# A change to a kernel

A Trainium2 kernel in raw Bass. Each change is traced through the code before it is run; then its result is given, and at the end why.

## The inputs

The reference program's inputs, by name, type and shape:

~~~text
x: float32 [4, 512, 256]
ctx_1024: float32 [4, 512, 256]
g_xattn: float32 [1]
g_ffn: float32 [1]
L0_ffn_gate_w: float32 [16, 256]
L0_ffn_up_w: float32 [16, 1024, 256]
L0_ffn_up_b: float32 [16, 1024]
L0_ffn_gw: float32 [16, 1024, 256]
L0_ffn_gb: float32 [16, 1024]
L0_ffn_down_w: float32 [16, 256, 1024]
L0_ffn_down_b: float32 [16, 256]
L0_ffn_sh_gate_w: float32 [512, 256]
L0_ffn_sh_up_w: float32 [512, 256]
L0_ffn_sh_down_w: float32 [256, 512]
~~~

## The kernel

This version passes the check below. Parts that the changes do not touch are left out, as marked.

~~~python
import concourse.bass as bass
from concourse import mybir
from contextlib import ExitStack
# ... lines 4 to 9 stand in the diff
B, S, D = 4, 512, 256
ST = S // P
NT = B * ST
KC = D // P
NK = 32
W = S // NK
CELL = W + 1
# ... lines 17 to 25 stand in the diff
E_, CAP, F = 16, 256, 1024
FT = F // P
SH = 512
SF = SH // P
NTOK = B * S
HROW = D + E_
SEG = 8
SEGT = NTOK // SEG
def prepare_distances(nc, h):
    ctx = ExitStack()
    with ctx:
        sb = lambda name, shape, dt=F32: ctx.enter_context(nc.sbuf_tensor(name, shape, dt))
        sem = lambda name: ctx.enter_context(nc.semaphore(name))
        X = h["X"]
        C = h["C"]
        ident = h["ident"]
        XN = sb("XN", [P, NT, D])
        CT = sb("CT", [P, KC, B, S])
        XT = sb("XT", [P, KC, B, S])
        XSQ = sb("XSQ", [P, KC, B, S])
        junk = sb("junkA", [P, D])
# ... lines 47 to 50 left out
        bbrow = sb("bbrow", [1, B, S])
        ones = sb("onesA", [P, P])
        d2 = sb("d2", [P, B, S])
        root = sb("root", [P, B, S])
        half_inv = sb("half_inv", [P, B, S])
        dt_ = [sb(f"dt{i}", [P, P, CELL]) for i in range(2)]
        bcol = sb("bcol", [P, 1])
        pidx = sb("pidx", [P, 2], I32)
# ... lines 59 to 71 left out
        block = ctx.enter_context(nc.Block())
        dd = h["dd"]
        @block.sync
        def _(sp):
            sp.dma_start(C[:, :, :], h["ctx"].rearrange("b (t p) d -> p (b t) d", p=P)).then_inc(c_in, 16)
            sp.wait_ge(zero_ready, 1)
            sp.dma_start(dd[:, 0:PAD, :], zpad[:, :].rearrange("p (r c) -> p r c", c=CELL)).then_inc(pad_out, 16)
            sp.dma_start(dd[:, PAD + S:DROWS, :], zpad[:, :].rearrange("p (r c) -> p r c", c=CELL)).then_inc(pad_out, 16)
            for it in range(ST):
                sp.wait_ge(w_evA, 2 * (it + 1))
                sp.wait_ge(w_evD, 2 * (it + 1))
                sp.dma_start(dd[:, PAD + it * P:PAD + (it + 1) * P, :], dt_[it % 2][:, :, :]).then_inc(d_out[it % 2], 16)
            sp.wait_ge(d_out0, 32)
            sp.wait_ge(d_out1, 32)
            sp.wait_ge(pad_out, 32)
        @block.gpsimd
        def _(pool):
            nc.gpsimd.memset(ident[:, :], 0.0).then_inc(pch, 1)
            pool.wait_ge(pch, 1)
            nc.gpsimd.affine_select(out=ident[:, :], in_=ident[:, :], compare_op=ALU.not_equal, fill=1.0, base=0,
                                    pattern=[[-1, P]], channel_multiplier=1).then_inc(ident_ready, 1)
            nc.gpsimd.memset(ones[:, :], 1.0).then_inc(ones_ready, 1)
            nc.gpsimd.memset(zpad[:, :], 0.0).then_inc(zero_ready, 1)
            nc.gpsimd.iota(pidx[:, 0:1], pattern=[[0, 1]], base=0, channel_multiplier=1).then_inc(pidx_ready, 1)
        @block.scalar
        def _(act):
            act.dma_start(X[:, :, :], h["x"].rearrange("b (t p) d -> p (b t) d", p=P)).then_inc(x_in, 16)
            act.wait_ge(c_in, 16)
            for i in range(NT):
                nc.scalar.activation(junk[:, :], C[:, i, :], ACT.Square, accum_out=aa[:, i:i + 1]).then_inc(ach, 1)
# ... lines 102 to 104 left out
            for g in range(KC * B):
                act.wait_ge(c_T, g + 1)
                nc.scalar.activation(CT[:, g % KC, g // KC, :], bank[g % 4][:, :], ACT.Copy, scale=-2.0).then_inc(c_Te, 1)
# ... lines 108 to 110 left out
            for it in range(ST):
# ... lines 112 to 116 left out
                for g in (0, 2):
# ... lines 118 to 120 left out
                    nc.scalar.activation(dt_[it % 2][:, :, 1 + 4 * g:5 + 4 * g].rearrange("p i w -> p w i"),
                                         bank[g][:, :].rearrange("p (w i) -> p w i", w=4), ACT.Copy).then_inc(w_evA, 1)
        @block.vector
        def _(dve):
            n = [0]
            def link(ins):
                n[0] += 1
                ins.then_inc(vch, 1)
                dve.wait_ge(vch, n[0])
            nc.vector.memset(lnhalf[:, :], -0.6931471805599453)
            dve.wait_ge(pidx_ready, 1)
# ... lines 132 to 137 stand in the diff
                last = nc.vector.bn_stats(bnst[:, i, :], X[:, i, :])
            link(last)
            for i in range(NT):
                last = nc.vector.bn_aggr(mv[:, i, :], bnst[:, i, :])
            link(last)
            nc.vector.tensor_scalar(out=sd[:, 0, :], in0=mv[:, :, 1], scalar1=EPS, scalar2=None, op0=ALU.add).then_inc(var_ready, 1)
            dve.wait_ge(root_ready, 1)
            dve.wait_ge(var_ready, 1)
            link(nc.vector.reciprocal(sd[:, 2, :], sd[:, 1, :]))
            link(nc.vector.tensor_tensor(out=sd[:, 3, :], in0=sd[:, 0, :], in1=sd[:, 2, :], op=ALU.mult))
            link(nc.vector.tensor_tensor(out=sd[:, 2, :], in0=sd[:, 3, :], in1=sd[:, 1, :], op=ALU.add))
            link(nc.vector.tensor_scalar(out=sd[:, 3, :], in0=sd[:, 2, :], scalar1=0.5, scalar2=None, op0=ALU.mult))
            link(nc.vector.reciprocal(sd[:, 2, :], sd[:, 3, :]))
            for i in range(NT):
                nc.vector.tensor_scalar(out=XN[:, i, :], in0=X[:, i, :], scalar1=mv[:, i, 0:1], scalar2=sd[:, 2, i:i + 1],
                                        op0=ALU.subtract, op1=ALU.mult).then_inc(xn_ready, 1)
# ... lines 154 to 159 left out
            for it in range(ST):
                if it:
                    dve.wait_ge(w_T, 4 * it)
                for b in range(B):
                    dve.wait_ge(d_done, 4 * it + b + 1)
                    nc.vector.tensor_scalar(out=d2[:, b, :], in0=bank[4 + b][:, :], scalar1=aa[:, b * ST + it:b * ST + it + 1],
                                            scalar2=TINY, op0=ALU.add, op1=ALU.max).then_inc(d_evac, 1)
# ... lines 167 to 171 left out
                nc.vector.tensor_tensor(out=root[:, :, :], in0=root[:, :, :], in1=XSQ[:, 0, :, :], op=ALU.add).then_inc(newton, 1)
# ... lines 173 to 181 left out
        def _(pe):
# ... lines 183 to 191 left out
            for g in range(KC * B):
                pe.wait_ge(xn_ready, (g // KC + 1) * ST)
                if g >= 4:
                    pe.wait_ge(x_Te, g - 3)
                for t in range(ST):
                    last = nc.tensor.transpose(bank[4 + g % 4][:, t * P:(t + 1) * P],
                                               XN[:, (g // KC) * ST + t, (g % KC) * P:(g % KC + 1) * P], ident[:, :])
# ... lines 199 to 208 left out
            for it in range(ST):
# ... lines 210 to 220 left out
                rv = root[:, :, :].rearrange("p b (k w) -> p (b k) w", w=W)
                for w in range(W):
                    last = nc.tensor.transpose(bank[w // 4][:, (w % 4) * P:(w % 4 + 1) * P], rv[:, :, w], ident[:, :])
                    if w % 4 == 3:
                        last.then_inc(w_T, 1)
def accumulate_costs(nc, h):
    ctx = ExitStack()
# ... lines 228 to 493 stand in the diff
        sb = lambda name, shape, dt=F32: ctx.enter_context(nc.sbuf_tensor(name, shape, dt))
        sem = lambda name: ctx.enter_context(nc.semaphore(name))
        X, ident, ids = h["X"], h["ident"], h["ids"]
        H = sb("H", [P, NT, D])
        HT = sb("HT", [P, KC, NTOK])
        bnst = sb("bnstR", [P, NT, 6])
        mv = sb("mvR", [P, NT, 2])
        sd = sb("sdR", [P, 4, NT])
        gw = sb("gwR", [E_, D])
        gz = sb("gz", [P, KC, SEG, P])
        swn = sb("swn", [P, 2, SF, D])
        sdn = sb("sdn", [P, KC, SH])
        swT = sb("swT", [P, 2, KC, SH])
        sdT = sb("sdT", [P, SF, D])
        sil = sb("sil", [P, 2, 512])
        hid = sb("hid", [P, 2, SF, 512])
        sout = sb("sout", [P, 2, 2 * D])
        score = sb("score", [P, SEGT])
        scT = sb("scT", [P, 2, P])
        junk = sb("junkR", [P, SEGT])
        T = sb("T", [P, 8])
        bit = sb("bit", [P, 1], I32)
# ... lines 516 to 521 left out
        posi = sb("posi", [P, 3, 2 * P], I32)
# ... lines 523 to 537 left out
        s_done, s_ready, c_ready, t_done = sem("s_doneR"), sem("s_readyR"), sem("c_readyR"), sem("t_doneR")
# ... lines 539 to 547 left out
        block = ctx.enter_context(nc.Block())
        @block.sync
        def _(sp):
# ... lines 551 to 568 left out
        def _(pool):
            nc.gpsimd.iota(iot[:, :], pattern=[[1, P]], base=0, channel_multiplier=0).then_inc(pch, 1)
            nc.gpsimd.iota(posi[:, 2, 0:1], pattern=[[0, 1]], base=0, channel_multiplier=1).then_inc(pch, 1)
            nc.gpsimd.memset(gz[:, :, :, :], 0.0).then_inc(pch, 1)
            nc.gpsimd.memset(zero[:, :], 0.0).then_inc(pch, 1)
            nc.gpsimd.iota(bit[:, :], pattern=[[0, 1]], base=1 << ROUNDS, channel_multiplier=0).then_inc(pch, 1)
            nc.gpsimd.memset(T[:, :], 0.0).then_inc(pch, 1)
        @block.scalar
        def _(act):
# ... lines 578 to 592 left out
            for g in range(6):
                act.wait_ge(sw_T, g + 1)
                dst = swT[:, g // 2, g % 2, :] if g < 4 else sdT[:, 2 * (g - 4):2 * (g - 4) + 2, :].rearrange("p f d -> p (f d)")
# ... lines 596 to 610 left out
        def _(dve):
            n = [0]
            def link(ins):
                n[0] += 1
                ins.then_inc(vch, 1)
                dve.wait_ge(vch, n[0])
# ... lines 617 to 652 left out
            with dve.Fori(0, ROUNDS) as r:
# ... lines 654 to 658 left out
                nc.vector.tensor_scalar(out=junk[:, :], in0=score[:, :], scalar1=T[:, 1:2], scalar2=0.0, op0=ALU.is_ge, op1=ALU.add,
                                        accum_out=cnt[:, 0:1]).then_inc(t_done, 1)
# ... lines 661 to 666 left out
            nc.vector.tensor_scalar(out=gt[:, :], in0=score[:, :], scalar1=T[:, 0:1], scalar2=0.0, op0=ALU.is_gt, op1=ALU.add,
                                    accum_out=cnt[:, 0:1])
            nc.vector.tensor_scalar(out=eq[:, :], in0=score[:, :], scalar1=T[:, 0:1], scalar2=0.0, op0=ALU.is_equal, op1=ALU.add,
                                    accum_out=cnt[:, 1:2]).then_inc(t_done, 1)
# ... lines 671 to 722 left out
        def _(pe):
# ... lines 724 to 773 left out
            for g in range(6):
                if g >= 2:
                    pe.wait_ge(sw_Te, g - 1)
                for t in range(4):
                    if g < 4:
                        src = swn[:, g // 2, t, (g % 2) * P:(g % 2 + 1) * P]
                    else:
                        src = sdn[:, t % 2, (2 * (g - 4) + t // 2) * P:(2 * (g - 4) + t // 2 + 1) * P]
# ... lines 782 to 806 left out
def run_experts(nc, h):
    ctx = ExitStack()
    with ctx:
        sb = lambda name, shape, dt=F32: ctx.enter_context(nc.sbuf_tensor(name, shape, dt))
        sem = lambda name: ctx.enter_context(nc.semaphore(name))
        two = lambda name: [sem(f"{name}{i}") for i in range(2)]
        ident, ids = h["ident"], h["ids"]
# ... lines 814 to 824 left out
        tr = [ctx.enter_context(nc.psum_tensor(f"tr{i}", [P, 512], F32)) for i in range(3)]
# ... lines 826 to 833 left out
        block = ctx.enter_context(nc.Block())
        NG = 13
        uses = [5, 4, 4]
        WU, WG, WD = 0, FT * D, 2 * FT * D
# ... lines 838 to 846 left out
        def _(sp):
            sp.dma_start(bn[:, 0, :], h["up_b"].rearrange("e (t p) -> (e t) p", p=P)).then_inc(bn_in, 16)
            sp.dma_start(bn[:, 1, :], h["gb"].rearrange("e (t p) -> (e t) p", p=P)).then_inc(bn_in, 16)
            def load(n, k):
                    e = n * 2 + k
                    sp.dma_start(wn[k][:, WU:WG].rearrange("p (o t d) -> p o t d", o=1, t=FT), up_w[:, one(e), :, :]).then_inc(w_in[k], 16)
                    sp.dma_start(wn[k][:, WG:WD].rearrange("p (o t d) -> p o t d", o=1, t=FT), gw[:, one(e), :, :]).then_inc(w_in[k], 16)
                    sp.dma_start(wn[k][:, WD:].rearrange("p (o t f) -> p o t f", o=1, t=KC), dw[:, one(e), :, :]).then_inc(w_in[k], 16)
                    sp.dma_start(db[k][:, :].rearrange("p (o d) -> p o d", o=1), dbv[:, one(e), :]).then_inc(w_in[k], 16)
            for k in range(2):
                load(0, k)
            with sp.Fori(1, PAIRS) as n:
                for k in range(2):
                    sp.wait_ge(tr_done[2], n * 8 + (4 * k - 4))
                    sp.wait_ge(ou[k], n)
                    load(n, k)
        @block.gpsimd
        def _(pool):
# ... lines 865 to 890 left out
        def sources(q, k):
            if q < 8:
                m, kc, hf = q // 4, (q % 4) // 2, q % 2
                base = (WU, WG)[m]
# ... lines 895 to 906 left out
        def _(pe):
# ... lines 908 to 955 left out
        def _(act):
            def take(n, k):
                for q in range(0, NG, 3):
                    act.wait_ge(tr_done[0], n * 10 + (k * 5 + q // 3 + 1))
                    ins = nc.scalar.activation(target(q, k), tr[0][:, :], ACT.Copy)
# ... lines 961 to 983 left out
        def _(dve):
# ... lines 985 to 989 left out
            def hidden(n, k, e):
                for ft in range(FT):
                    dve.wait_ge(s_rdy, n * (2 * FT) + (k * FT + ft + 1))
                    dve.wait_ge(u_done, n * (2 * FT) + (k * FT + ft + 1))
                    col = bass.ds(e * FT + ft, 1) if not isinstance(e, int) else slice(e * FT + ft, e * FT + ft + 1)
                    nc.vector.scalar_tensor_tensor(out=hid[:, ft, :], in0=ups[ft % 2][:, :], scalar=bT[:, 0, col], in1=sil[:, ft % 2, :],
                                                   op0=ALU.add, op1=ALU.mult).then_inc(h_rdy, 1)
            def output(n, k, e):
                dve.wait_ge(o_done, n * 2 + (k + 1))
                dve.wait_ge(so_free[k], n + 1)
                for f in range(2):
                    nc.vector.tensor_tensor(out=tmp[:, f, :], in0=ops[:, f, :], in1=db[k][:, :], op=ALU.add).then_inc(t_rdy, 1)
                dve.wait_ge(t_rdy, n * 4 + (2 * k + 2))
                for f in range(2):
                    col = bass.ds(e + D, 1) if not isinstance(e, int) else slice(e + D, e + D + 1)
# ... lines 1005 to 1022 left out
def finish(nc, h):
    ctx = ExitStack()
    with ctx:
        sem = lambda name: ctx.enter_context(nc.semaphore(name))
        X, tg = h["X"], h["tg"]
        acc = ctx.enter_context(nc.sbuf_tensor("accF", [P, NT, D], F32))
        acc_in = [sem(f"acc_inF{b}") for b in range(B)]
        sums, stored = sem("sumsF"), sem("storedF")
        block = ctx.enter_context(nc.Block())
        av = h["accum"].rearrange("(t p) d -> p t d", p=P)
        ov = h["out"].rearrange("b (t p) d -> p (b t) d", p=P)
        @block.sync
        def _(sp):
            for b in range(B):
                sp.dma_start(acc[:, b * ST:(b + 1) * ST, :], av[:, b * ST:(b + 1) * ST, :]).then_inc(acc_in[b], 16)
            for b in range(B):
                sp.wait_ge(sums, b + 1)
                sp.dma_start(ov[:, b * ST:(b + 1) * ST, :], X[:, b * ST:(b + 1) * ST, :]).then_inc(stored, 16)
            sp.wait_ge(stored, 16 * B)
        @block.vector
        def _(dve):
            for b in range(B):
                dve.wait_ge(acc_in[b], 16)
                r = slice(b * ST, (b + 1) * ST)
                nc.vector.scalar_tensor_tensor(out=X[:, r, :], in0=acc[:, r, :], scalar=tg[:, 1:2], in1=X[:, r, :],
                                               op0=ALU.mult, op1=ALU.add).then_inc(sums, 1)
def build(nc, x, ctx_rows, g_xattn, g_ffn, gate_w, up_w, up_b, gw, gb, down_w, down_b, sh_gate_w, sh_up_w, sh_down_w, out):
    dram = lambda name, shape, dt=F32: nc.dram_tensor(name, shape, dt, kind="Internal").ap()
# ... lines 1051 to 1057 stand in the diff
    with ctx:
# ... lines 1059 to 1065 stand in the diff
        h["ids"] = sb("ids", [P, 2 * E_], I32)
        with ExitStack() as attend:
# ... lines 1068 to 1074 stand in the diff
        route(nc, h)
        run_experts(nc, h)
        finish(nc, h)
_INS = ['x', 'ctx_1024', 'g_xattn', 'g_ffn', 'L0_ffn_gate_w', 'L0_ffn_up_w', 'L0_ffn_up_b', 'L0_ffn_gw', 'L0_ffn_gb',
        'L0_ffn_down_w', 'L0_ffn_down_b', 'L0_ffn_sh_gate_w', 'L0_ffn_sh_up_w', 'L0_ffn_sh_down_w']
_OUT = (B, S, D)
def kernel(**inputs):
# ... lines 1082 to 1094 left out
~~~

## The check

Each version is built for the chip and then run in the instruction-level simulator with its race detector on. The run must end, and the outputs must be finite and agree with the reference within bounds. A version can fail by a data race, a semaphore race, a deadlock, NaN or inf, wrong values, a read of memory that it has not written, or a refusal by the build. The simulator fills memory that was never written with NaN and refuses most reads of bytes that still belong to an earlier tile.

## Change 1, to the kernel above

~~~diff
--- before.py
+++ after.py
@@ -4,6 +4,7 @@
 F32 = mybir.dt.float32
 BF16 = mybir.dt.bfloat16
 I32 = mybir.dt.int32
+F16 = mybir.dt.float16
 ALU = mybir.AluOpType
 ACT = mybir.ActivationFunctionType
 P = 128
@@ -17,9 +18,9 @@
 PAD = 32
 STEPS = S + NK
 HALF = 16
-LOOPS = STEPS // (2 * HALF)
+RING = 2 * HALF
+CHUNKS = STEPS // RING
 DROWS = PAD + S + NK
-MROW = 2 * W + 4
 BIG = 1e30
 EPS = 1e-5
 TINY = 1e-18
@@ -132,6 +133,8 @@
             link(nc.vector.tensor_scalar(out=pidx[:, 1:2], in0=pidx[:, 0:1], scalar1=NK - 1, scalar2=None, op0=ALU.bitwise_and))
             link(nc.vector.tensor_scalar(out=bcol[:, 0:1], in0=pidx[:, 1:2], scalar1=0.0, scalar2=BIG, op0=ALU.is_equal, op1=ALU.mult))
             link(nc.vector.tensor_scalar(out=h["first_block"][:, :], in0=pidx[:, 1:2], scalar1=0.0, scalar2=None, op0=ALU.is_equal))
+            link(nc.vector.tensor_scalar(out=h["not_first"][:, :], in0=pidx[:, 1:2], scalar1=0.0, scalar2=None, op0=ALU.not_equal))
+            link(nc.vector.tensor_copy(h["block_id"][:, :], pidx[:, 1:2]))
             link(nc.vector.tensor_scalar(out=h["last_block"][:, :], in0=pidx[:, 1:2], scalar1=float(NK - 1), scalar2=None, op0=ALU.is_equal))
             dve.wait_ge(x_in, 16)
             for i in range(NT):
@@ -228,266 +231,311 @@
     with ctx:
         sb = lambda name, shape, dt=F32: ctx.enter_context(nc.sbuf_tensor(name, shape, dt))
         sem = lambda name: ctx.enter_context(nc.semaphore(name))
-        RING = 2 * HALF
         GR = 4
         dist = [sb(f"dist{i}", [P, HALF * CELL]) for i in range(2)]
         rows = sb("rowsB", [P, RING + 1, CELL])
         upper = sb("upper", [P, RING, CELL])
         left0 = sb("left0", [P, 1])
         isup = sb("isup", [P, GR, W])
-        mring = sb("mring", [P, RING, 3, W], BF16)
-        marks = h["marks"]
-        tch, last_kept = sem("tchB"), sem("last_kept")
+        points = [sb(f"points{i}", [P, W, 2, RING]) for i in range(2)]
+        column = [sb(f"column{i}", [P, W, 2, RING]) for i in range(2)]
+        leave = [sb(f"leave{i}", [P, W, RING]) for i in range(2)]
+        exit_ = sb("exit", [P, W, RING + 1])
+        passed = sb("passed", [P, 2, RING])
+        dexit_ring = [sb(f"dexit_ring{i}", [P, RING]) for i in range(2)]
+        when = sb("when", [P, 2, STEPS])
+        when0 = sb("when0", [P, 2, STEPS])
+        tch, set_up = sem("tchB"), sem("set_upB")
         dist_in = [sem(f"dist_in{i}") for i in range(2)]
         rows_ready = [sem(f"rows_ready{i}") for i in range(2)]
-        marks_ready = [sem(f"marks_ready{i}") for i in range(2)]
-        marks_kept = [sem(f"marks_kept{i}") for i in range(2)]
+        points_ready, first_ready, column_ready = sem("points_ready"), sem("first_ready"), sem("column_ready")
+        leave_ready, leave_kept, exit_ready, exit_kept = sem("leave_ready"), sem("leave_kept"), sem("exit_ready"), sem("exit_kept")
+        dleave, dexit, steps = h["dleave"], h["dexit"], h["steps"]
         dd = h["dd"]
         skew = bass.AP(dd.tensor, dd.offset, [[NK * DROWS * CELL, B], [(DROWS - 1) * CELL, NK], [1, DROWS * CELL]])
         block = ctx.enter_context(nc.Block())
         @block.sync
         def _(sp):
-            with sp.Fori(0, LOOPS) as it:
+            with sp.Fori(0, CHUNKS) as c:
                 for hf in range(2):
-                    sp.wait_ge(rows_ready[hf], it + 1)
-                    sp.dma_start(dist[hf][:, :], skew[:, :, bass.ds((it * RING + (PAD + hf * HALF)) * CELL, HALF * CELL)])\
+                    sp.wait_ge(rows_ready[hf], c + 1)
+                    sp.dma_start(dist[hf][:, :], skew[:, :, bass.ds((c * RING + (PAD + hf * HALF)) * CELL, HALF * CELL)])\
                         .then_inc(dist_in[hf], 16)
-        @block.gpsimd
-        def _(pool):
-            nc.gpsimd.memset(marks[:, STEPS:, :, :], 0.0).then_inc(last_kept, 1)
-        def mark(g, part):
-            lo = g * GR
-            diag, up = rows[:, lo:lo + GR, 0:W], rows[:, lo:lo + GR, 1:CELL]
-            left, m = rows[:, lo + 1:lo + 1 + GR, 0:W], mring[:, lo:lo + GR, :, :]
-            if part == 0:
-                nc.vector.tensor_tensor(out=isup[:, :, :], in0=up, in1=diag, op=ALU.is_lt)
-            if part == 1:
-                nc.vector.tensor_tensor(out=m[:, :, 2, :], in0=left, in1=upper[:, lo:lo + GR, 1:CELL], op=ALU.is_lt)
-            if part == 2:
-                nc.vector.tensor_tensor(out=m[:, :, 1, :], in0=isup[:, :, :], in1=m[:, :, 2, :], op=ALU.is_gt)
-            if part == 3:
-                nc.vector.scalar_tensor_tensor(out=m[:, :, 0, :], in0=isup[:, :, :], scalar=0.5, in1=m[:, :, 2, :],
-                                               op0=ALU.is_lt, op1=ALU.is_gt)
         @block.vector
         def _(dve):
+            def mark(c_par, slot):
+                g, part = (slot // 8 - 1) % (RING // GR), slot % 8
+                lo = g * GR
+                pt = points[1 - c_par if slot < 8 else c_par]
+                diag, up, left = rows[:, lo:lo + GR, 0:W], rows[:, lo:lo + GR, 1:CELL], rows[:, lo + 1:lo + 1 + GR, 0:W]
+                out = lambda s: pt[:, :, s, lo:lo + GR].rearrange("p w t -> p t w")
+                if part == 0:
+                    nc.vector.tensor_tensor(out=isup[:, :, :], in0=up, in1=diag, op=ALU.is_lt)
+                if part == 1:
+                    nc.vector.tensor_tensor(out=out(0), in0=left, in1=upper[:, lo:lo + GR, 1:CELL], op=ALU.is_lt)
+                if part == 3:
+                    nc.vector.scalar_tensor_tensor(out=out(1), in0=isup[:, :, :], scalar=0.5, in1=out(0), op0=ALU.is_lt, op1=ALU.is_gt)
+            def leave_block(c, c_par, slot):
+                x = (slot - 8) % 64
+                pt = points[1 - c_par if slot >= 8 else c_par]
+                w, part = x // 4, x % 4
+                if x == 0:
+                    dve.wait_ge(exit_kept, c + 1)
+                    nc.vector.tensor_tensor(out=dexit_ring[c_par][:, :], in0=exit_[:, W - 1, 1:RING + 1], in1=exit_[:, W - 1, 0:RING], op=ALU.subtract)
+                    nc.vector.tensor_copy(exit_[:, 0:W - 1, 0], exit_[:, 0:W - 1, RING])
+                elif x == 2:
+                    dve.wait_ge(first_ready, c + 1)
+                    col = column[1 - c_par]
+                    nc.vector.tensor_tensor_scan(out=exit_[:, 0, 1:RING + 1], data0=col[:, 0, 0, :], data1=col[:, 0, 1, :],
+                                                 initial=exit_[:, 0, 0:1], op0=ALU.max, op1=ALU.max)
+                elif x == 5:
+                    nc.vector.tensor_copy(exit_[:, W - 1:W, 0], exit_[:, W - 1:W, RING])
+                elif w >= 1 and part == 0:
+                    src = exit_[:, w - 1, 1:RING + 1]
+                    nc.vector.tensor_tensor(out=passed[:, :, :], in0=pt[:, w, :, :],
+                                            in1=bass.AP(src.tensor, src.offset, [list(src.ap[0]), [-1, 2], [1, RING]]), op=ALU.mult)
+                elif w >= 1 and part == 2:
+                    nc.vector.tensor_tensor_scan(out=exit_[:, w, 1:RING + 1], data0=passed[:, 0, :], data1=passed[:, 1, :],
+                                                 initial=exit_[:, w, 0:1], op0=ALU.max, op1=ALU.max)
+            def leave_column(c, c_par, slot):
+                x = (slot - 17) % 64
+                new, old = (1 - c_par, c_par) if slot >= 17 else (c_par, 1 - c_par)
+                if x % 4:
+                    return
+                if x == 0:
+                    dve.wait_ge(column_ready, c + 1)
+                    dve.wait_ge(leave_kept, c + 1)
+                w = x // 4
+                nc.vector.tensor_tensor_scan(out=leave[new][:, w, :], data0=column[new][:, w, 0, :], data1=column[new][:, w, 1, :],
+                                             initial=leave[old][:, w, RING - 1:RING], op0=ALU.max, op1=ALU.max)
+            def aside(c, c_par, slot):
+                mark(c_par, slot)
+                if slot == 5:
+                    nc.vector.tensor_copy(rows[:, 0, :], rows[:, RING, :])
+                leave_block(c, c_par, slot)
+                leave_column(c, c_par, slot)
+            from_left = [(p - 1) % NK for p in range(NK)]
+            def chunk(c, c_par):
+                dve.sem_clear(tch)
+                for u in range(RING):
+                    hf = u // HALF
+                    cur, prev = rows[:, u + 1, :], rows[:, u if u else RING, :]
+                    shuffle = nc.vector.stream_shuffle(left0[:, :], prev[:, W:CELL], from_left)
+                    if u % HALF == 0:
+                        shuffle.then_inc(rows_ready[1 - hf], 1)
+                    if u == 3:
+                        shuffle.then_inc(points_ready, 1)
+                    if u == 5:
+                        shuffle.then_inc(exit_ready, 1)
+                    if u == 8:
+                        shuffle.then_inc(leave_ready, 1)
+                    nc.vector.tensor_tensor(out=upper[:, u, 1:CELL], in0=prev[:, 0:W], in1=prev[:, 1:CELL], op=ALU.min).then_inc(tch, 1)
+                    aside(c, c_par, 2 * u)
+                    if u % HALF == 0:
+                        dve.wait_ge(dist_in[hf], c * 16 + 16)
+                    dve.wait_ge(tch, 2 * u + 1)
+                    nc.vector.tensor_tensor_scan(out=cur, data0=upper[:, u, :], data1=dist[hf][:, (u % HALF) * CELL:(u % HALF + 1) * CELL],
+                                                 initial=left0[:, :], op0=ALU.min, op1=ALU.add).then_inc(tch, 1)
+                    aside(c, c_par, 2 * u + 1)
+                    dve.wait_ge(tch, 2 * u + 2)
             nc.vector.memset(rows[:, :, :], BIG)
+            for i in range(2):
+                nc.vector.memset(points[i][:, :, :, :], 0.0)
+                nc.vector.memset(leave[i][:, :, :], 0.0)
+            nc.vector.memset(exit_[:, :, :], 0.0)
             nc.vector.memset(upper[:, :, :], BIG).then_inc(tch, 1)
             dve.wait_ge(tch, 1)
             nc.vector.tensor_scalar(out=rows[:, RING, 0:1], in0=h["first_block"][:, :], scalar1=-BIG, scalar2=BIG,
                                     op0=ALU.mult, op1=ALU.add).then_inc(tch, 1)
             dve.wait_ge(tch, 2)
+            dve.wait_ge(set_up, 3)
             dve.sem_inc(rows_ready[0], 1)
-            from_left = [(p - 1) % NK for p in range(NK)]
-            with dve.Fori(0, LOOPS) as it:
-                dve.sem_clear(tch)
-                for u in range(RING):
-                    hf = u // HALF
-                    cur, prev = rows[:, u + 1, :], rows[:, u if u else RING, :]
-                    g = (u // GR - 1) % (RING // GR)
-                    shuffle = nc.vector.stream_shuffle(left0[:, :], prev[:, W:CELL], from_left)
-                    if u % HALF == 0:
-                        shuffle.then_inc(rows_ready[1 - hf], 1)
-                    if u % HALF == 2 * GR:
-                        shuffle.then_inc(marks_ready[1 - hf], 1)
-                    nc.vector.tensor_tensor(out=upper[:, u, 1:CELL], in0=prev[:, 0:W], in1=prev[:, 1:CELL], op=ALU.min).then_inc(tch, 1)
-                    if u % HALF == GR:
-                        dve.wait_ge(marks_kept[hf], it + 1)
-                    if u % GR in (0, 2):
-                        mark(g, (0, None, 3)[u % GR])
-                    if u % HALF == 0:
-                        dve.wait_ge(dist_in[hf], it * 16 + 16)
-                    dve.wait_ge(tch, 2 * u + 1)
-                    nc.vector.tensor_tensor_scan(out=cur, data0=upper[:, u, :], data1=dist[hf][:, (u % HALF) * CELL:(u % HALF + 1) * CELL],
-                                                 initial=left0[:, :], op0=ALU.min, op1=ALU.add).then_inc(tch, 1)
-                    if u % GR < 2:
-                        mark(g, 1 + u % GR)
-                    if u == 2:
-                        nc.vector.tensor_copy(rows[:, 0, :], rows[:, RING, :])
-                    dve.wait_ge(tch, 2 * u + 2)
-            for part in range(4):
-                mark(RING // GR - 1, part)
-                nc.vector.tensor_copy(left0[:, :], rows[:, 0, 0:1]).then_inc(tch, 1)
-                dve.wait_ge(tch, 2 * RING + part + 1)
-            nc.vector.tensor_copy(left0[:, :], rows[:, 0, 0:1]).then_inc(marks_ready[1], 1)
+            with dve.Fori(0, CHUNKS // 2) as n:
+                for c_par in range(2):
+                    chunk(n * 2 + c_par, c_par)
+            chunk(CHUNKS - 1, 0)
+            dve.sem_clear(tch)
+            n = 0
+            for c in (CHUNKS, CHUNKS + 1):
+                for slot in range(64):
+                    if c == CHUNKS + 1 and slot > 13:
+                        break
+                    if c == CHUNKS and slot < 8 or slot % 4 == 1 or slot % 2 == 0:
+                        before = n
+                        if c == CHUNKS:
+                            aside(c, c % 2, slot)
+                        else:
+                            leave_block(c, c % 2, slot) if slot <= 8 else None
+                            leave_column(c, c % 2, slot)
+                        n += 1
+                        tick = nc.vector.tensor_copy(left0[:, :], rows[:, 0, 0:1])
+                        tick.then_inc(tch, 1)
+                        dve.wait_ge(tch, n)
+                        if slot == 4:
+                            dve.sem_inc(points_ready, 1) if c == CHUNKS else None
+                        if slot == 8:
+                            dve.sem_inc(exit_ready, 1)
+                        if slot == 14 and c == CHUNKS or slot == 13 and c == CHUNKS + 1:
+                            dve.sem_inc(leave_ready, 1)
         @block.scalar
         def _(act):
-            for hf in range(2):
-                act.sem_inc(marks_kept[hf], 1)
-            with act.Fori(0, LOOPS) as it:
-                for hf in range(2):
-                    act.wait_ge(marks_ready[hf], it + 1 + hf)
-                    nc.scalar.activation(marks[:, bass.ds(it * RING + hf * HALF, HALF), :, :].rearrange("p r m w -> p (r m w)"),
-                                         mring[:, hf * HALF:(hf + 1) * HALF, :, :].rearrange("p r m w -> p (r m w)"), ACT.Copy)\
-                        .then_inc(marks_kept[hf], 1)
+            act.sem_inc(exit_kept, 4)
+            with act.Fori(0, CHUNKS // 2) as n:
+                for c_par in range(2):
+                    act.wait_ge(exit_ready, n * 2 + (c_par + 3))
+                    nc.scalar.activation(dexit[:, bass.ds(n * (2 * RING) + c_par * RING, RING)], dexit_ring[c_par][:, :], ACT.Copy).then_inc(exit_kept, 1)
+            act.wait_ge(exit_ready, CHUNKS + 2)
+            nc.scalar.activation(dexit[:, (CHUNKS - 1) * RING:], dexit_ring[0][:, :], ACT.Copy).then_inc(exit_kept, 1)
+        @block.gpsimd
+        def _(pool):
+            nc.gpsimd.iota(steps[:, :], pattern=[[1, STEPS]], base=0, channel_multiplier=0,
+                           allow_small_or_imprecise_dtypes=True).then_inc(set_up, 1)
+            for i in range(2):
+                nc.gpsimd.memset(column[i][:, :, :, :], 0.0).then_inc(set_up, 1)
+            pool.wait_ge(set_up, 3)
+            nc.gpsimd.tensor_scalar(out=when[:, 0, :], in0=steps[:, :], scalar1=0.0, scalar2=None, op0=ALU.add).then_inc(set_up, 1)
+            nc.gpsimd.tensor_scalar(out=when[:, 1, :], in0=steps[:, :], scalar1=-0.75, scalar2=None, op0=ALU.add).then_inc(set_up, 1)
+            pool.wait_ge(set_up, 5)
+            nc.gpsimd.tensor_scalar(out=when0[:, :, :], in0=when[:, :, :], scalar1=h["not_first"][:, :], scalar2=None, op0=ALU.mult).then_inc(set_up, 1)
+            pool.wait_ge(set_up, 6)
+            pool.sem_inc(first_ready, 1)
+            pool.sem_inc(column_ready, 1)
+            pool.sem_inc(leave_kept, 2)
+            def entries(c, c_par):
+                pool.wait_ge(points_ready, c + 2)
+                at = lambda tab: tab[:, :, bass.ds(c * RING, RING)]
+                nc.gpsimd.tensor_tensor(out=column[c_par][:, 0, :, :], in0=points[c_par][:, 0, :, :], in1=at(when0), op=ALU.mult).then_inc(first_ready, 1)
+                nc.gpsimd.tensor_tensor(out=column[c_par][:, 1:W, :, :], in0=points[c_par][:, 1:W, :, :],
+                                        in1=at(when).unsqueeze(1).to_broadcast([P, W - 1, 2, RING]), op=ALU.mult).then_inc(column_ready, 1)
+            def keep(c, c_par):
+                pool.wait_ge(leave_ready, c + 3)
+                new, old = leave[c_par], leave[1 - c_par]
+                nc.gpsimd.tensor_tensor(out=dleave[:, :, bass.ds(c * RING + (RING + 1), RING - 1)], in0=new[:, :, 1:RING], in1=new[:, :, 0:RING - 1],
+                                        op=ALU.subtract)
+                nc.gpsimd.tensor_tensor(out=dleave[:, :, bass.ds(c * RING + RING, 1)], in0=new[:, :, 0:1], in1=old[:, :, RING - 1:RING],
+                                        op=ALU.subtract).then_inc(leave_kept, 1)
+            with pool.Fori(0, CHUNKS // 2) as n:
+                for c_par in range(2):
+                    entries(n * 2 + c_par, c_par)
+                    keep(n * 2 + (c_par - 1), 1 - c_par)
+            entries(CHUNKS - 1, 0)
+            keep(CHUNKS - 2, 1)
+            keep(CHUNKS - 1, 0)
 def trace_path(nc, h):
     ctx = ExitStack()
     with ctx:
         sb = lambda name, shape, dt=F32: ctx.enter_context(nc.sbuf_tensor(name, shape, dt))
         sem = lambda name: ctx.enter_context(nc.semaphore(name))
-        marks = h["marks"]
-        SLOT = HALF + 2
-        gives = [sb(f"gives{i}", [P, SLOT, MROW], BF16) for i in range(2)]
-        lefts = [sb(f"lefts{i}", [P, SLOT, MROW], BF16) for i in range(2)]
-        on = sb("on", [P, 2 * HALF, MROW], BF16)
-        given = sb("given", [P, MROW])
-        kz = sb("kz", [P, 2])
-        tch, ini = sem("tchC"), sem("iniC")
-        slot_ready = [sem(f"slot_ready{i}") for i in range(2)]
-        half_done = [sem(f"half_done{i}") for i in range(2)]
-        om_out = [sem(f"om_out{i}") for i in range(2)]
-        om = h["om"]
-        skew = bass.AP(om.tensor, om.offset, [[NK * DROWS * MROW, B], [(DROWS - 1) * MROW, NK], [1, DROWS * MROW]])
+        dleave, dexit, steps = h["dleave"], h["dexit"], h["steps"]
+        step1 = sb("step1", [P, STEPS])
+        junk = sb("junkC", [P, STEPS])
+        last, not_last = h["last_block"], sb("not_last", [P, 1])
+        entry = sb("entry", [P, 1])
+        found = sb("found", [P, 2])
+        at = sb("at", [P, W + 1])
+        ati = sb("ati", [P, W + 1], I32)
+        atf = sb("atf", [P, W + 1])
+        span = sb("span", [P, 2, W], F16)
+        tch, span_ready, span_out = sem("tchC"), sem("span_ready"), sem("span_out")
         block = ctx.enter_context(nc.Block())
-        def pairs(row, first, gap, n):
-            return bass.AP(row.tensor, row.offset + first, [list(row.ap[0]), [2, n], [gap, 2]])
-        def back(row):
-            return bass.AP(row.tensor, row.offset + 2 * W + 1, [list(row.ap[0]), [-1, 2 * W]])
         @block.vector
         def _(dve):
             n = [0]
             def link(ins):
                 n[0] += 1
-                ins.then_inc(ini, 1)
-                dve.wait_ge(ini, n[0])
-            nc.vector.tensor_scalar(out=kz[:, 0:1], in0=h["first_block"][:, :], scalar1=1.0, scalar2=None, op0=ALU.mult)
-            link(nc.vector.tensor_scalar(out=kz[:, 1:2], in0=h["first_block"][:, :], scalar1=-1.0, scalar2=1.0, op0=ALU.mult, op1=ALU.add))
-            for m, (s, op) in enumerate(((1, ALU.mult), (0, ALU.max), (1, ALU.mult))):
-                link(nc.vector.tensor_scalar(out=marks[:, 0:STEPS, m, 0], in0=marks[:, 0:STEPS, m, 0], scalar1=kz[:, s:s + 1],
-                                             scalar2=None, op0=op))
-            link(nc.vector.memset(marks[:, STEPS - 1, :, :], 0.0))
-            link(nc.vector.memset(marks[:, STEPS - 1:STEPS + 1, 1, W - 1:W], 1.0))
-            for i in range(2):
-                nc.vector.memset(gives[i][:, :, :], 0.0)
-                last = nc.vector.memset(lefts[i][:, :, :], 1.0)
-            nc.vector.memset(given[:, :], 0.0)
-            link(last)
-            link(nc.vector.memset(on[:, :, :], 0.0))
-            link(nc.vector.tensor_copy(on[:, 0, 2 * W:2 * W + 1], h["last_block"][:, :]))
-            last_init = n[0]
-            h["init_count"] = last_init
-            from_right = [(p + 1) % NK for p in range(NK)]
-            dve.sem_inc(half_done[1], 1)
-            with dve.Fori(0, LOOPS) as it:
+                ins.then_inc(tch, 1)
+                dve.wait_ge(tch, n[0])
+            def look(out, steps_, e, table):
+                link(nc.vector.scalar_tensor_tensor(out=junk[:, :], in0=steps_, scalar=e, in1=table, op0=ALU.is_le, op1=ALU.mult, accum_out=out))
+            nc.vector.memset(entry[:, :], float(STEPS - 1))
+            nc.vector.tensor_scalar(out=not_last[:, :], in0=last[:, :], scalar1=-1.0, scalar2=1.0, op0=ALU.mult, op1=ALU.add)
+            link(nc.vector.tensor_scalar(out=step1[:, :], in0=steps[:, :], scalar1=1.0, scalar2=None, op0=ALU.add))
+            look(found[:, 0:1], step1[:, :], entry[:, :], dexit[:, :])
+            link(nc.vector.tensor_scalar(out=dexit[:, :], in0=dexit[:, :], scalar1=not_last[:, :], scalar2=None, op0=ALU.mult))
+            link(nc.vector.scalar_tensor_tensor(out=dexit[:, 0:1], in0=found[:, 0:1], scalar=last[:, :], in1=dexit[:, 0:1], op0=ALU.mult, op1=ALU.add))
+            from_right = [min(k + 1, NK - 1) for k in range(NK)]
+            with dve.Fori(0, NK - 1) as _:
                 dve.sem_clear(tch)
-                k = 0
-                for u in reversed(range(2 * HALF)):
-                    hf, r = u // HALF, u % HALF
-                    cur, prev = on[:, u, :], on[:, (u + 1) % (2 * HALF), :]
-                    if r == HALF - 1:
-                        dve.wait_ge(slot_ready[hf], 3 * it + 3)
-                        dve.wait_ge(om_out[hf], 16 * it + 16)
-                        nc.vector.tensor_copy(kz[:, 0:1], kz[:, 1:2])
-                        nc.vector.stream_shuffle(gives[hf][:, 1:HALF + 1, 2 * W], gives[hf][:, 2:HALF + 2, 0], from_right)
-                        nc.vector.stream_shuffle(lefts[hf][:, 0:HALF, 2 * W + 1], lefts[hf][:, 1:HALF + 1, 1], from_right).then_inc(tch, 1)
-                        k += 1
-                        dve.wait_ge(tch, k)
-                    shuffle = nc.vector.stream_shuffle(cur[:, 2 * W + 2:2 * W + 3], prev[:, 2:3], from_right)
-                    if r == HALF - 1:
-                        shuffle.then_inc(half_done[1 - hf], 1)
-                    here = bass.AP(prev.tensor, prev.offset + 2, [list(prev.ap[0]), [2, W + 1], [0, 2]])
-                    nc.vector.tensor_tensor(out=pairs(given[:, :], 0, 3, W + 1), in0=pairs(gives[hf][:, r + 1, :], 0, 3, W + 1), in1=here,
-                                            op=ALU.mult).then_inc(tch, 1)
-                    k += 1
-                    dve.wait_ge(tch, k)
-                    nc.vector.tensor_tensor_scan(out=back(cur), data0=back(lefts[hf][:, r, :]), data1=back(given[:, :]),
-                                                 initial=cur[:, 2 * W + 2:2 * W + 3], op0=ALU.mult, op1=ALU.add).then_inc(tch, 1)
-                    k += 1
-                    dve.wait_ge(tch, k)
-            nc.vector.memset(given[:, :], 0.0).then_inc(half_done[0], 1)
-        @block.scalar
-        def _(act):
-            act.wait_ge(ini, 9)
-            with act.Fori(0, LOOPS) as it:
-                for hf in (1, 0):
-                    act.wait_ge(half_done[hf], it + 1)
-                    mk = marks[:, bass.ds((it * -(2 * HALF)) + ((LOOPS - 1) * 2 * HALF + hf * HALF), SLOT), :, :]
-                    nc.scalar.activation(gives[hf][:, :, 0:2 * W:2], mk[:, :, 0, :], ACT.Copy).then_inc(slot_ready[hf], 1)
-                    nc.scalar.activation(gives[hf][:, :, 3:2 * W + 3:2], mk[:, :, 1, :], ACT.Copy).then_inc(slot_ready[hf], 1)
-                    nc.scalar.activation(lefts[hf][:, :, 1:2 * W + 1:2], mk[:, :, 2, :], ACT.Copy).then_inc(slot_ready[hf], 1)
+                nc.vector.stream_shuffle(entry[:, :], found[:, 0:1], from_right).then_inc(tch, 1)
+                dve.wait_ge(tch, 1)
+                nc.vector.scalar_tensor_tensor(out=junk[:, :], in0=step1[:, :], scalar=entry[:, :], in1=dexit[:, :], op0=ALU.is_le,
+                                               op1=ALU.mult, accum_out=found[:, 0:1]).then_inc(tch, 1)
+                dve.wait_ge(tch, 2)
+            dve.sem_clear(tch)
+            n[0] = 0
+            link(nc.vector.tensor_scalar(out=entry[:, :], in0=entry[:, :], scalar1=not_last[:, :], scalar2=None, op0=ALU.mult))
+            link(nc.vector.scalar_tensor_tensor(out=entry[:, :], in0=last[:, :], scalar=float(STEPS - 1), in1=entry[:, :], op0=ALU.mult, op1=ALU.add))
+            link(nc.vector.tensor_scalar(out=at[:, W:W + 1], in0=entry[:, :], scalar1=-1.0, scalar2=None, op0=ALU.add))
+            for w in reversed(range(W)):
+                look(at[:, w:w + 1], steps[:, :], at[:, w + 1:w + 2], dleave[:, w, RING:])
+            link(nc.vector.tensor_copy(ati[:, :], at[:, :]))
+            link(nc.vector.tensor_copy(atf[:, :], ati[:, :]))
+            link(nc.vector.tensor_tensor(out=at[:, :], in0=at[:, :], in1=atf[:, :], op=ALU.subtract))
+            link(nc.vector.scalar_tensor_tensor(out=at[:, :], in0=at[:, :], scalar=4.0, in1=atf[:, :], op0=ALU.mult, op1=ALU.add))
+            nc.vector.tensor_scalar(out=span[:, 0, :], in0=at[:, 0:W], scalar1=h["block_id"][:, :], scalar2=None, op0=ALU.subtract)
+            nc.vector.tensor_scalar(out=span[:, 1, :], in0=atf[:, 1:W + 1], scalar1=h["block_id"][:, :], scalar2=None, op0=ALU.subtract)\
+                .then_inc(span_ready, 1)
         @block.sync
         def _(sp):
-            for hf in range(2):
-                sp.sem_inc(om_out[hf], 16)
-            with sp.Fori(0, LOOPS) as it:
-                for hf in (1, 0):
-                    sp.wait_ge(half_done[hf], it + 2)
-                    sp.dma_start(skew[:, :, bass.ds(it * -(2 * HALF * MROW) + (PAD + (LOOPS - 1) * 2 * HALF + hf * HALF) * MROW, HALF * MROW)],
-                                 on[:, hf * HALF:(hf + 1) * HALF, :].rearrange("p r c -> p (r c)")).then_inc(om_out[hf], 16)
-            for hf in range(2):
-                sp.wait_ge(om_out[hf], 16 * LOOPS + 16)
+            sp.wait_ge(span_ready, 1)
+            sp.dma_start(h["spans"].rearrange("s p w -> p s w"), span[:, :, :]).then_inc(span_out, 16)
+            sp.wait_ge(span_out, 16)
 def align(nc, h):
     ctx = ExitStack()
     with ctx:
         sb = lambda name, shape, dt=F32: ctx.enter_context(nc.sbuf_tensor(name, shape, dt))
         sem = lambda name: ctx.enter_context(nc.semaphore(name))
         X, C = h["X"], h["C"]
-        rows = [sb(f"rows{i}", [P, P, MROW], BF16) for i in range(2)]
+        span = sb("spanD", [P, 2, B * S], F16)
+        begun = sb("begun", [P, 2, B * S], F16)
         path = sb("path", [P, ST, B * S])
-        identb = h["identb"]
+        row = sb("row_id", [P, ST])
         g = sb("gD", [P, 2])
         tg = h["tg"]
-        tp = [ctx.enter_context(nc.psum_tensor(f"pD{i}", [P, 8 * P], BF16)) for i in range(4)]
-        acc = [ctx.enter_context(nc.psum_tensor(f"aD{i}", [P, 2 * D], F32)) for i in range(4)]
-        rows_in = [sem(f"rows_in{i}") for i in range(2)]
-        ib, t_done, evA, evD, g_in, tg_ready = sem("ib"), sem("t_doneD"), sem("evAD"), sem("evDD"), sem("g_in"), sem("tg_ready")
-        sums, x1_ready = sem("sums"), sem("x1_ready")
+        acc = [ctx.enter_context(nc.psum_tensor(f"aD{i}", [P, 2 * D], F32)) for i in range(8)]
+        span_in, row_ready, g_in, tg_ready = sem("span_in"), sem("row_ready"), sem("g_in"), sem("tg_ready")
+        begun_ready, path_ready, sums = sem("begun_ready"), sem("path_ready"), sem("sums")
         block = ctx.enter_context(nc.Block())
         @block.sync
         def _(sp):
+            sv = h["spans"].rearrange("s p w -> (s p w)")
+            sp.dma_start(span[:, :, :].rearrange("p s j -> p (s j)"), bass.AP(sv.tensor, sv.offset, [[0, P], [1, 2 * B * S]])).then_inc(span_in, 16)
             sp.dma_start(g[:, 0:1], bass.AP(h["g_xattn"].tensor, h["g_xattn"].offset, [[0, P], [1, 1]])).then_inc(g_in, 16)
             sp.dma_start(g[:, 1:2], bass.AP(h["g_ffn"].tensor, h["g_ffn"].offset, [[0, P], [1, 1]])).then_inc(g_in, 16)
-            for it in range(ST):
-                if it >= 2:
-                    sp.wait_ge(t_done, 2 * (it - 1))
-                sp.dma_start(rows[it % 2][:, :, :], h["om"][:, PAD + it * P:PAD + (it + 1) * P, :]).then_inc(rows_in[it % 2], 16)
-        @block.tensor
-        def _(pe):
-            pe.wait_ge(ib, 1)
-            for it in range(ST):
-                pe.wait_ge(rows_in[it % 2], 16 * (it // 2 + 1))
-                for half in range(2):
-                    n = 2 * it + half
-                    if n >= 4:
-                        pe.wait_ge((evA, evD)[half], n // 2 - 1)
-                    for w in range(8):
-                        last = nc.tensor.transpose(tp[n % 4][:, w * P:(w + 1) * P], rows[it % 2][:, :, 2 * (8 * half + w) + 2], identb[:, :])
-                    last.then_inc(t_done, 1)
-            pe.wait_ge(evA, ST)
-            pe.wait_ge(evD, ST)
-            for b in range(B):
-                for jp in range(2):
-                    n = 2 * b + jp
-                    if n >= 4:
-                        pe.wait_ge(x1_ready, 2 * (n - 3))
-                    for j in range(2):
-                        jt = 2 * jp + j
-                        for it in range(ST):
-                            last = nc.tensor.matmul(acc[n % 4][:, j * D:(j + 1) * D], path[:, it, b * S + jt * P:b * S + (jt + 1) * P],
-                                                    C[:, b * ST + it, :], start=(it == 0), stop=(it == ST - 1))
-                    last.then_inc(sums, 1)
-        def evacuate(eng, n):
-            it, half = n // 2, n % 2
-            dst = path[:, it, :].rearrange("p (k w) -> p w k", w=W)[:, 8 * half:8 * half + 8, :]
-            return eng(dst, tp[n % 4][:, :].rearrange("p (w k) -> p w k", w=8))
+        @block.gpsimd
+        def _(pool):
+            nc.gpsimd.iota(row[:, :], pattern=[[P, ST]], base=0, channel_multiplier=1, allow_small_or_imprecise_dtypes=True).then_inc(row_ready, 1)
         @block.scalar
         def _(act):
             act.wait_ge(g_in, 32)
             nc.scalar.activation(tg[:, :], g[:, :], ACT.Tanh).then_inc(tg_ready, 1)
-            for it in range(ST):
-                act.wait_ge(t_done, 2 * it + 1)
-                evacuate(lambda o, i: nc.scalar.activation(o, i, ACT.Copy), 2 * it).then_inc(evA, 1)
         @block.vector
         def _(dve):
-            nc.vector.tensor_copy(identb[:, :], h["ident"][:, :]).then_inc(ib, 1)
+            dve.wait_ge(row_ready, 1)
+            dve.wait_ge(span_in, 16)
             for it in range(ST):
-                dve.wait_ge(t_done, 2 * it + 2)
-                evacuate(nc.vector.tensor_copy, 2 * it + 1).then_inc(evD, 1)
+                nc.vector.tensor_scalar(out=begun[:, it % 2, :], in0=span[:, 0, :], scalar1=row[:, it:it + 1], scalar2=None, op0=ALU.is_le).then_inc(begun_ready, 1)
+                dve.wait_ge(begun_ready, it + 1)
+                nc.vector.scalar_tensor_tensor(out=path[:, it, :], in0=span[:, 1, :], scalar=row[:, it:it + 1], in1=begun[:, it % 2, :],
+                                               op0=ALU.is_ge, op1=ALU.mult).then_inc(path_ready, 1)
             dve.wait_ge(tg_ready, 1)
             for n in range(2 * B):
                 dve.wait_ge(sums, n + 1)
                 for j in range(2):
-                    nc.vector.scalar_tensor_tensor(out=X[:, 2 * n + j, :], in0=acc[n % 4][:, j * D:(j + 1) * D], scalar=tg[:, 0:1],
-                                                   in1=X[:, 2 * n + j, :], op0=ALU.mult, op1=ALU.add).then_inc(x1_ready, 1)
+                    nc.vector.scalar_tensor_tensor(out=X[:, 2 * n + j, :], in0=acc[n][:, j * D:(j + 1) * D], scalar=tg[:, 0:1],
+                                                   in1=X[:, 2 * n + j, :], op0=ALU.mult, op1=ALU.add)
+        @block.tensor
+        def _(pe):
+            for n in range(2 * B):
+                b, jp = n // 2, n % 2
+                for j in range(2):
+                    jt = 2 * jp + j
+                    for it in range(ST):
+                        if n == 0 and j == 0:
+                            pe.wait_ge(path_ready, it + 1)
+                        last = nc.tensor.matmul(acc[n][:, j * D:(j + 1) * D], path[:, it, b * S + jt * P:b * S + (jt + 1) * P],
+                                                C[:, b * ST + it, :], start=(it == 0), stop=(it == ST - 1))
+                last.then_inc(sums, 1)
 def route(nc, h):
     ctx = ExitStack()
     with ctx:
@@ -1051,7 +1099,7 @@
     h = dict(x=x, ctx=ctx_rows, g_xattn=g_xattn, g_ffn=g_ffn, gate_w=gate_w, up_w=up_w, up_b=up_b, gw=gw, gb=gb, down_w=down_w,
              down_b=down_b, sh_gate_w=sh_gate_w, sh_up_w=sh_up_w, sh_down_w=sh_down_w, out=out)
     h["dd"] = dram("distances", (P, DROWS, CELL))
-    h["om"] = dram("on_path", (P, DROWS, MROW), BF16)
+    h["spans"] = dram("spans", (2, P, W), F16)
     h["hx"] = dram("token_rows", (NTOK, HROW))
     h["accum"] = dram("ffn_sum", (NTOK, D))
     ctx = ExitStack()
@@ -1059,7 +1107,8 @@
         sb = lambda name, shape, dt=F32: ctx.enter_context(nc.sbuf_tensor(name, shape, dt))
         h["X"] = sb("X", [P, NT, D])
         h["ident"] = sb("ident", [P, P])
-        h["identb"] = sb("identb", [P, P], BF16)
+        h["block_id"] = sb("block_id", [P, 1])
+        h["not_first"] = sb("not_first", [P, 1])
         h["first_block"] = sb("first_block", [P, 1])
         h["last_block"] = sb("last_block", [P, 1])
         h["tg"] = sb("tg", [P, 2])
@@ -1068,7 +1117,9 @@
             h["C"] = attend.enter_context(nc.sbuf_tensor("C", [P, NT, D], F32))
             prepare_distances(nc, h)
             with ExitStack() as walk:
-                h["marks"] = walk.enter_context(nc.sbuf_tensor("marks", [P, STEPS + 2, 3, W], BF16))
+                h["dleave"] = walk.enter_context(nc.sbuf_tensor("dleave", [P, W, RING + STEPS], F32))
+                h["dexit"] = walk.enter_context(nc.sbuf_tensor("dexit", [P, STEPS], F32))
+                h["steps"] = walk.enter_context(nc.sbuf_tensor("steps", [P, STEPS], F32))
                 accumulate_costs(nc, h)
                 trace_path(nc, h)
             align(nc, h)
~~~

### Trace

1. Hunks, in the diff's order.
 - Constants: F16 is added, RING = 32, CHUNKS = 544 // 32 = 17, and MROW is gone.
 - prepare_distances: writes `not_first` and `block_id`.
 - accumulate_costs: new buffers `points`, `column`, `leave`, `exit_`, `passed`, `dexit_ring`, `when`, `when0`. New semaphores are set_up, points_ready, first_ready, column_ready, leave_ready, leave_kept, exit_ready and exit_kept. DVE, ACT and Pool all get new loops.
 - trace_path: a search over `dexit` and `dleave` produces `span`, stored to DRAM `spans`.
 - align: `span` is broadcast in, `path` is built on DVE, and the matmuls use eight PSUM banks.
 - build: `spans`, `block_id`, `not_first`, `dleave`, `dexit` and `steps` are allocated.

2. Space. Per partition, `dleave` is 16*576*4 = 36864 bytes. `points` and `column` are 8192 each, `leave` is 4096, `when` and `when0` are 4352 each, and X and C are 16384 each. The walk totals about 110 KB, far below the roughly 208 KiB usable. In align, `acc` is 8 tiles of 512 fp32, exactly one bank each, eight in all.

3. Set-up. Is anything read before it is written? Pool does the iota and two `column` memsets (set_up = 3), then waits 3. It writes `when` (5), waits 5, writes `when0` (6), and waits 6. DVE memsets `rows`, `points`, `leave`, `exit_` and `upper` and waits `set_up` 3. `not_first` and `block_id` are written through `link` in the earlier block. All new names have a writer.

4. Same-engine hazards on DVE. An even-slot op is covered by `dve.wait_ge(tch, 2 * u + 2)`. An odd-slot op is covered by the next step's wait on `upper`, since the ScalarE/VectorE queues are strict FIFO and `upper` follows it. So a distance of two slots is enough.
 - mark: isup at slot 0, out(0) at 1, both read at 3. The row 0 copy at slot 5 is read at slot 8.
 - leave_block: `passed` at x = 4w, scan at 4w+2, next product at 4w+4. The last scan, x = 62, is slot 6 of the following chunk, and `dexit_ring` reads it at slot 8. All distances are at least two.
 - leave_column: each scan touches one w, and its initial value came a chunk earlier.

5. exit_kept. `act.sem_inc(exit_kept, 4)`, and ACT copy k raises it to k + 5 after waiting `exit_ready` k + 3 (signalled in chunk k+2, at u = 5). The ring slot k % 2 is rewritten in chunk k + 4, whose wait is c + 1 = k + 5. For k = 0: written in chunk 2, kept at 5, rewritten in chunk 4 after waiting 5. The bound is exact.

6. points and column. `entries(k)` waits points_ready k + 2, signalled by the u = 3 shuffle of chunk k + 1, after the last mark at slot 3. It raises first_ready and column_ready to k + 2. Chunk c waits c + 1 at slots 10 and 17, so entries(c-1) is done. points[k % 2] is next written at slot 9 of chunk k + 2, after chunk k + 1 waited on both. column[k % 2] is next written by entries(k+2), which needs chunk k+3 at u = 3. Its last reader, x = 60, sits at slot 13 of chunk k + 2. Ordered.

7. leave, the producer side. In chunk c from slot 17, `new, old = (1 - c_par, c_par)`: it writes leave for chunk c-1. This continues to x = 60, slot 13 of chunk c+1. The u = 8 shuffle of chunk c+1 makes leave_ready c + 2, and `keep(k)` waits k + 3. So keep(k) starts in chunk k+2 at about slot 16, with all of leave for chunk k present.

8. leave, the release side. `pool.sem_inc(leave_kept, 2)`, and the first keep is keep(-1), which gives 3. So keep(k) gives k + 4. Chunk c waits `dve.wait_ge(leave_kept, c + 1)`, which means keep(c-3) is done. Does that cover every reader of the overwritten buffer? Chunk c overwrites leave[1 - c_par], holding chunk c-3. keep(c-3) reads it as `new`, and is covered. keep(c-2) also reads it, as `old`: `in1=old[:, :, RING - 1:RING]`. That one gives leave_kept c + 2, which is not waited for.

9. By number, chunk 2: the u = 8 shuffle makes leave_ready 3, releasing keep(0), with new = leave[0] and old = leave[1]. DVE goes on to slot 17 in the same u = 8. It waits column_ready 3 (entries(1), which also needs chunk 2's u = 3) and leave_kept 3 (keep(-1), released back in chunk 1). Both can be met before keep(0) runs. DVE then writes `leave[1][:, 0, :]`, including element 31. Pool's second instruction in keep(0) reads `leave[1][:, 0:16, 31]`. Nothing later on DVE before slot 17 waits for keep(0).

10. Could another semaphore close it? column_ready comes from entries(c-1), which Pool issues before keep(c-2), so it says nothing of keep(c-2). exit_kept comes from ACT. The next wait on leave_kept is a chunk later. No printed line orders the pair. The pair recurs in a middle chunk: chunk 9 waits 10 = keep(6), while keep(7) reads leave[0] as chunk 9 rewrites it. It recurs in the tail too: c = 17 waits 18 = keep(14), while keep(15) is still open.

11. Timing does not hide it. Pool first does a [P, 16, 31] subtract of 496 elements at about 2.6 cycles each, around 1 µs, before the `old` read. DVE needs only a few short instructions to reach the write. In chunk 3 and later the old value is live data, so values could be wrong as well, but the unordered access exists already in chunk 2.

12. Remaining places. In trace_path each dependent step goes through `link` or tch 1 and 2. tch is cleared only after its last wait. In align, `begun` is waited before use, path_ready gates each first matmul, and each `sums` wait guards a separate bank. `dleave` is written from column 0 (keep(-1)) to 575 and read from 32. In the tail, exit_kept 19 is met by copy 14, so no deadlock shows.

13. Weighing. The accesses in steps 3 to 7 and 12 are ordered. The pair in steps 8 to 10 is not: DVE's scan into `leave` against Pool's read of `old` in the same chunk, on every chunk from early on. Since a race detector is on, the forecast is a data race, met ahead of any comparison of values.

Verdict before the run: it fails with a data race (chance of passing: 6 in 100).

### Result

The version failed with a data race.

~~~text
RaceCondition: Single-core race (core 0)
READ(leave0) without proper synchronization with prior op WRITE(leave0) which is DVE instruction #348, but this READ is only synchronized with DVE instructions through #342.
Prior Instruction I-1015 : DVE TensorScalarPtr wait:S[leave_kept]>=R[DVE_tmp_974] out=[dt.float32@leave0_set:[[512, 128], [1, 32]]] in=[dt.float32@column0_set:[[1024, 128], [1, 32]], dt.float32@leave1_set+31:[[512, 128], [1, 1]], dt.float32@column0_set+32:[[1024, 128], [1, 32]]] op0=AluOpType.max reverse0=False op1=AluOpType.max reverse1=False apply_transpose=False is_tensor_scalar_addr=False is_scalar_tensor_tensor=True is_tensor_tensor_scan=True negate_second_output=False 
Current Instruction I-1718 :  PL TensorTensor out=[dt.float32@dleave_set:R[Pool_tmp_1723][[9216, 128], [576, 16]]] in=[dt.float32@leave1_set:[[512, 128], [32, 16]], dt.float32@leave0_set+31:[[512, 128], [32, 16]]] op=AluOpType.subtract  update:S[leave_kept]++1
~~~

## Trying a fix

Step 8 found this fault. The message's pair is one chunk before step 9's: keep(-1), I-1718, reads leave0 element 31 as `old`, while chunk 1's scan I-1015 (DVE #348) needed only leave_kept 2, the initial count. It must wait for keep(c-2), count c + 2.

~~~diff
--- before.py
+++ after.py
@@ -305,5 +305,5 @@
                 if x == 0:
                     dve.wait_ge(column_ready, c + 1)
-                    dve.wait_ge(leave_kept, c + 1)
+                    dve.wait_ge(leave_kept, c + 2)
                 w = x // 4
                 nc.vector.tensor_tensor_scan(out=leave[new][:, w, :], data0=column[new][:, w, 0, :], data1=column[new][:, w, 1, :],
~~~

Waiting c + 2 puts both reads of keep(c-2) before the rewrite. Chunk 0 is met by the initial 2. The risk is deadlock: keep(c-2) needs leave_ready c + 1, given at u = 8 before slot 17, and entries(c-1) before it needs only u = 3. In the tail, 19 comes from keep(15), released at slot 14. No cycle shows. A second race or wrong values hidden by the early stop remain the main doubt. Chance of passing: 85 in 100.

The patched version failed with a data race.

~~~text
RaceCondition: Single-core race (core 0)
READ(rowsB) without proper synchronization with prior op WRITE(rowsB) which is DVE instruction #3045, but this READ is only synchronized with DVE instructions through #3044.
Prior Instruction I-1448 : DVE TensorCopy out=[dt.float32@rowsB_set:[[561, 128], [1, 17]]] in=[dt.float32@rowsB_set+544:[[561, 128], [1, 17]]] 
Current Instruction I-1450 : DVE TensorCopy out=[dt.float32@left0_set:[[1, 128], [1, 1]]] in=[dt.float32@rowsB_set:[[561, 128], [1, 1]]]  update:S[tchB]++1
~~~

### A second try, on top of the first

The `leave` race is gone and another fault that it hid now shows, in the tail. At c = CHUNKS, slot 5, `aside` copies `rows[:, RING, :]` into `rows[:, 0, :]`: I-1448, DVE #3045, input offset 544 = 32 * 17. Right behind it `tick` reads `rows[:, 0, 0:1]` into left0: I-1450, synchronized only through #3044. The wait on tch stands after `tick`, so nothing orders that read behind the copy; queue order alone does not, so trace step 4's two-slot distance is broken by `tick` itself. The change's own tail loop set this off. `tick` needs only some readable source, and must read nothing that its slot writes. Row RING fits: chunk CHUNKS - 1 finished it before its last wait, and the tail never writes it. No other pair inside one tail slot reads what that slot writes.

~~~diff
--- before.py
+++ after.py
@@ -369,5 +369,5 @@
                             leave_column(c, c % 2, slot)
                         n += 1
-                        tick = nc.vector.tensor_copy(left0[:, :], rows[:, 0, 0:1])
+                        tick = nc.vector.tensor_copy(left0[:, :], rows[:, RING, 0:1])
                         tick.then_inc(tch, 1)
                         dve.wait_ge(tch, n)
~~~

`tick` now reads row 32, final since the wait on tch 64 in chunk 16, so it depends on nothing in its slot. left0 has no reader afterwards, so no value changes. Counts stay: the tail still raises tch once per slot and waits for it, and the handoffs 18 and 19 are met. What is left is a fault behind the tail, in trace_path, align or the values themselves; their waits recount cleanly. Chance of passing: 86 in 100.

The patched version passed the check.

The pass confirms both patches together; it was not run on a chip. Both cure: slot 17 now follows keep(c-2)'s read of `old`, and `tick` no longer reads the row that its slot writes. Given up is the overlap of chunk c's first leave scans with keep(c-2), whose first subtract is awaited too although it never reads `old`. The forecast's "once per slot" holds only for the tail slots that run. The second try's "Right behind it" is not exact: at slot 5 `leave_column` has x = 52 and issues the scan of w = 13 between the copy, I-1448, and `tick`, I-1450. No wait stands between the copy and `tick` all the same.

## Why change 1 failed

A rewrite must wait for the last reader of its buffer: `keep` reads `leave` as `new` in one call and as `old` in the next, but the wait was sized for the first. Before the change, each ACT copy read only its own half of `mring`, and `marks_kept` counted that copy.

The second rule: a read of what an earlier instruction wrote needs a wait or an explicit drain that covers the write, on the same engine too. The skill's VectorE page says that the `DRAIN` that follows every DVE op does not make such a read safe; it measured stale reads between two consecutive instructions, and one instruction in between removed them. The check does not count an instruction in between as an ordering, and reported the pair with the scan between. Before the change, the row 0 copy came in step u = 2 of the loop, and the closing copies into `left0` ran after the loop's last wait.

A chip would be exposed to the `leave` race too: the skill's overview says that engines are parallel and that unsynchronised access to one memory is a real hazard. The subtract of keep(-1) fills only `dleave` column 0, which `dleave[:, w, RING:]` never reads, but later instances feed columns that are read. A stale `tick` would change no result, as nothing reads `left0` afterwards; the second patch removes the unordered pair but changes no value that the kernel uses. Wrong values on a chip: not run.

The trace in hindsight. The forecast was right, and step 8 decided it. Step 11's "In chunk 3 and later the old value is live data" starts too late: keep(0), in chunk 2, needs the zero in `leave1` for `dleave` column 32, which is read. Its timing of about 1 µs is an estimate, not run.

Step 4 missed the second fault. "The row 0 copy at slot 5 is read at slot 8" fits the chunks, but in the tail `tick` reads row 0 within slot 5. So step 13's "The accesses in steps 3 to 7 and 12 are ordered" is too wide. The patched version's pass supports the absence of a deadlock and the ordering in steps 5 to 7, in the simulator.

To carry over. When a two-buffer hand-over lets the consumer also read the previous buffer, count the release semaphore for the last reader of each buffer, starting with the initial credit, because a wait sized for the main reader is one round short. Check a drained tail separately: its filler instructions have reads of their own.
